# A change to a kernel

A Trainium2 kernel in raw Bass. Each change is traced through the code before it is run; then its result is given, and at the end why.

## The inputs

From the reference program:

~~~python
kernel_name = 'mk_sandwich_d1_jaxref_r4_e4b3e1'
~~~

The reference program's inputs, by name, type and shape:

~~~text
L0_attn_x: float32 [8, 512, 256]
L0_attn_W_qkv: float32 [768, 256]
L0_attn_W_o: float32 [256, 256]
L0_attn_W_LTM: float32 [16, 16, 16]
L0_attn_V_gs: float32 [16]
L0_attn_V_T0: float32 [16]
L0_attn_beta_tau: float32 [16]
L0_attn_beta_gm: float32 [16]
L0_attn_C_ch: float32 [16]
L0_attn_gamma: float32 [16]
L0_attn_alpha_ppd: float32 [1]
L0_attn_IC_threshold: float32 [1]
L0_ffn_W_fc: float32 [1024, 256]
L0_ffn_W_proj: float32 [256, 1024]
~~~

## The kernel

This version passes the check below. Parts that the changes do not touch are left out, as marked.

~~~python
from contextlib import ExitStack
import numpy as np
import concourse.bass as bass
from concourse import mybir
F32 = mybir.dt.float32
F32R = mybir.dt.float32r
BF16 = mybir.dt.bfloat16
ALU = mybir.AluOpType
ACT = mybir.ActivationFunctionType
AX = mybir.AxisListType
B, L, D, H, DK, F = 8, 512, 256, 16, 16, 1024
P = 128
# ... lines 13 to 25 left out
STEPS, BETA, THRESHOLD = 5, 0.9, 1.0
# ... lines 27 to 48 left out
def build(nc, x, w_qkv, w_o, w_fc, w_proj, w_ltm, head_params, shared_params, ident, head_mask, pick, out):
    ctx = ExitStack()
    with ctx:
# ... lines 52 to 72 left out
        gvt = sb("gvt", [P, HALVES])
        rch = sb("rch", [P, HALVES])
        ret = sb("ret", [P, HALVES * DK])
        coef = sb("coef", [P, HALVES * DK])
        wblk = sb("wblk", [P, HALVES, DK, HH])
        summer = sb("summer", [P, HALVES, 4, GRP, 4 * HH])
        eps_sb = sb("eps_sb", [P, 3])
        ksum = sb("ksum", [P, KT, H])
        stats = [sb(f"stats{i}", [P, TILES, 6]) for i in range(4)]
        moments = [sb(f"moments{i}", [P, TILES, 2]) for i in range(4)]
        dev = [sb(f"dev{i}", [P, TILES]) for i in range(4)]
        rdev = [sb(f"rdev{i}", [P, TILES]) for i in range(4)]
        nmr = sb("nmr", [P, TILES])
        squares = {n: sb(f"squares{n}", [P, TILES]) for n in (1, 2, 3, 4)}
        spread = {n: sb(f"spread{n}", [P, TILES]) for n in (1, 4)}
        twice_mean = sb("twice_mean", [P, TILES])
        eight = sb("eight", [P, TILES])
        tail_nmr = sb("tail_nmr", [P, TILES])
        passed = sb("passed", [P, TILES, D])
        total = {n: sb(f"total{n}", [P, TILES]) for n in (1, 4)}
        minus_mean = {4: sb("minus_mean4", [P, TILES])}
        minus_mean_x = [sb(f"minus_mean_x{i}", [P, TILES]) for i in range(3)]
        minus_half = sb("minus_half", [P, TILES])
        xa = sb("xa", [P, TILES, D])
        xf = sb("xf", [P, KT, L])
        xt = sb("xt", [P, 2, KT, L], F32R)
        kc = sb("kc", [P, L])
        ksq = sb("ksq", [P, L])
        kdev = sb("kdev", [P, TILES * HH])
        krd = sb("krd", [P, TILES * HH])
        krx = sb("krx", [P, TILES, DK, HH])
        kf = sb("kf", [P, L])
        qf = sb("qf", [P, HALVES, L])
        vf = sb("vf", [P, HALVES, L])
        vrep = sb("vrep", [P, NV, L])
        v_rows = nc.dram_tensor("v_rows", (2 * HALVES, P, L), F32, kind="Internal").ap()
        state = sb("state", [P, NS, 2, L])
        prod = sb("prod", [P, NZ, 2, L])
        yt = sb("yt", [P, HALVES, L])
        oo = sb("oo", [P, TILES, D])
        x1 = [sb(f"x1_{i}", [P, TILES, D]) for i in range(2)]
        x1f = sb("x1f", [P, KT, L])
        x1t = sb("x1t", [P, 2, KT, L], F32R)
        hr = sb("hr", [P, 2, L])
        ht = sb("ht", [P, FT, L])
        yf = sb("yf", [P, TILES, D])
        spk = sb("spk", [P, TILES, D])
        sign = sb("sign", [P, 2, STEPS, 2, D], BF16)
        drive_sb = sb("drive_sb", [P, STEPS])
        ident_b = sb("ident_b", [P, P], BF16)
        wfc_raw = ht[:, :, :].rearrange("p f l -> p (f l)")[:, 0:KT * F].rearrange("p (t n) -> p t n", t=KT)
        wqkv_raw = state[:, :, :, :].rearrange("p z i l -> p (z i l)")[:, 0:KT * 3 * D].rearrange(
            "p (t n) -> p t n", t=KT)
        p_u = [ps(f"p_u{i}", [P, L]) for i in range(NU)]
        p_k = ps("p_k", [P, L])
        p_y = ps("p_y", [P, L])
# ... lines 129 to 135 stand in the diff
            k_proj k_sq k_var k_dev k_rdev k_spread k_scale k_done k_bank  v_proj v_done  q_proj q_done
            v_out hebb_done state_done prod_done sum_done y_done
            o_proj o_done n2_var n2_dev n2_step n2_done x1_done
            n3_var n3_dev n3_step n3_done  x1_turned x1t_done x1t_high x1t_low
            up_done relu_done h_done down_done yf_done
            sign_done count_done spk_done n4_stats n4_mean n4_var n4_dev n4_step n4_offset n4_done pool_step res_done
            tail_out tail_x1 tail_var2 tail_dev2 tail_var3 tail_dev3 tail_n3 tail_turned tail_high tail_low tail_up tail_relu tail_h
            tail_down tail_prod tail_var4 tail_dev4 tail_offset tail_norm4 tail_sum tail_res tail_step""".split()}
        v_in = [sem(f"v_in{i}") for i in range(NV)]
        def at(value):
            return max(value, 0) if isinstance(value, int) else value
        def run(iteration):
            iteration(0, True, False, False, True)
            iteration(1, True, True, False, True)
            iteration(2, True, True, True, True)
            for g in range(3, B - 1):
                iteration(g, True, True, True, True)
            iteration(B - 1, True, True, True, False)
        def tokens(u):
            return slice(u * P, (u + 1) * P)
        def heads_inside(a):
            return a.rearrange("(h e) n -> e h n", e=DK)
        def heads_first(w):
            return w.rearrange("p (c h e) -> p c h e", h=HH, e=DK)
        def heads_last(w):
            return w.rearrange("p (c e h) -> p c h e", h=HH, e=DK)
        def by_tile(a, b):
            return a[b * L:(b + 1) * L, :].rearrange("(u p) d -> p u d", p=P)
        LAST = B - 1
        def pair_cols(pair):
            return slice(2 * pair * P, 2 * (pair + 1) * P)
        def part(bank, i):
            return bank[:, i * D:(i + 1) * D]
        turn_bank = [p_a, p_y]
        TAIL_SET = {2: 1, 3: 2, 4: 1}
        up_bank = [p_u[2], p_k, p_u[0], p_u[1]]
        down_bank = [p_a, p_y, p_u[2], p_k]
        PASSES = ((0, 0), (0, 1), (1, 0))
        block = ctx.enter_context(nc.Block())
        @block.sync
        def _(sp):
            w_rows = w_qkv.rearrange("(t p) n -> p t n", p=P)
            sp.dma_start(xa[:, :, :], by_tile(x, 0)).then_inc(S["x_in"], 16)
            sp.dma_start(ident_sb[:, :], ident).then_inc(S["tables_in"], 16)
            sp.dma_start(wqkv_raw[:, :, 2 * D:3 * D], w_rows[:, :, 2 * D:3 * D]).then_inc(S["wv_in"], 16)
            sp.dma_start(wqkv_raw[:, :, 0:2 * D], w_rows[:, :, 0:2 * D]).then_inc(S["wkq_in"], 16)
            sp.dma_start(wfc_raw, w_fc.rearrange("(t p) n -> p t n", p=P)).then_inc(S["weights_in"], 16)
            sp.dma_start(wo_sb[:, :, :], w_o.rearrange("(t p) n -> p t n", p=P)).then_inc(S["weights_in"], 16)
            sp.dma_start(wproj_sb[:, :, :], w_proj.rearrange("(t p) n -> p t n", p=P)).then_inc(S["weights_in"], 16)
            def load_x(b):
                sp.wait_ge(S["xt_turned"], at(KT * b))
                sp.dma_start(xa[:, :, :], by_tile(x, b)).then_inc(S["x_in"], 16)
            def store_v(b, half):
                sp.wait_ge(S["v_done"], at(2 * b + half + 1))
                sp.dma_start(v_rows[(2 * b + half) % 4], vf[:, half, :]).then_inc(S["v_out"], 16)
            def spread_v(b, s):
                half, features = step_features(s)
                if s % HS == 0:
                    sp.wait_ge(S["v_out"], 16 * (2 * b + half + 1))
                for i, d in enumerate(features):
                    n = 2 * (SLOTS * b + s) + i
                    sp.wait_ge(S["hebb_done"], at(n - NV + 1))
                    rows = v_rows[(2 * b + half) % 4, d * HH:(d + 1) * HH, :]
                    sp.dma_start(vrep[:, n % NV, :], rows.unsqueeze(0).broadcast_to([DK, HH, L])).then_inc(
                        v_in[n % NV], 16)
            def store_out(b):
                sp.wait_ge(S["res_done"], at(b + 1))
                sp.dma_start(by_tile(out, b), x1[b % 2][:, :, :]).then_inc(S["out_done"], 16)
            def load_again(b):
                sp.wait_ge(S["out_done"], at(16 * (b - 1)))
                sp.dma_start(x1[b % 2][:, :, :], by_tile(x, b)).then_inc(S["again_in"], 16)
            load_x(1)
            store_v(0, 0)
            for g in range(B):
                for s in range(SLOTS):
                    spread_v(g, s)
                    if s == 4: store_v(g, 1)
                    if s == 2 and g >= 3: store_out(g - 3)
# ... lines 214 to 220 stand in the diff
            store_out(B - 2)
            for u in range(TILES):
                if u < TILES - 1:
                    sp.wait_ge(S["tail_sum"], u + 1)
                else:
                    sp.wait_ge(S["tail_res"], 1)
                row = LAST * L + u * P
                sp.dma_start(out[row:row + P, :], xa[:, u, :]).then_inc(S["out_done"], 16)
            sp.wait_ge(S["out_done"], 16 * (LAST + TILES))
        @block.tensor
        def _(pe):
            def turn_x(b, t):
                pe.wait_ge(S["k_done"], at(2 * b))
                pe.wait_ge(S["xt_done"], at(KT * b + t))
                pe.wait_ge(S["n1_done"], at(TILES * (b + 1)))
                for u in range(TILES):
                    last = pe.transpose(p_a[:, tokens(u)], xa[:, u, t * P:(t + 1) * P], ident_sb[:, :])
                last.then_inc(S["xt_turned"], 1)
            def project(b, first_col, done, bank=p_a):
                for t in range(KT):
                    for i, j in PASSES:
                        last = pe.matmul(bank[:, :], wqkv_s[:, i, t, first_col:first_col + P], xt[:, j, t, :],
                                         start=(t == i == j == 0), stop=(t == KT - 1 and i == 1))
                last.then_inc(S[done], 1)
            def project_v(b, half):
                pe.wait_ge(S["xt_low"], at(KT * (b + 1)))
                pe.wait_ge(S["k_done"], at(2 * b + half))
                if half == 0: pe.wait_ge(S["x1t_done"], at(KT * (b - 1) - 1))
                project(b, 2 * D + half * P, "v_proj")
            def project_k(b, half):
                pe.wait_ge(S["v_done"], at(2 * b + half + 1))
                project(b, D + half * P, "k_proj")
            def project_q(b, half):
                pe.wait_ge(S["k_dev"], at(2 * b + half + 1))
                project(b, half * P, "q_proj")
            def key_variance(b, half):
                pe.wait_ge(S["k_sq"], at(2 * b + half + 1))
                for u in range(TILES):
                    last = pe.matmul(p_a[:, u * HH:(u + 1) * HH], ksq[:, u * P:(u + 1) * P], mean_sb[:, :],
                                     start=True, stop=True)
                last.then_inc(S["k_var"], 1)
            def key_scale(b, half):
                pe.wait_ge(S["k_spread"], at(2 * b + half + 1))
                if b > 0 or half > 0: pe.wait_ge(S["q_done"], 2 * b + half + 1)
                for u in range(TILES):
                    scale = krx[:, u, :, :].rearrange("p e h -> p (e h)")
                    last = pe.transpose(p_a[:, tokens(u)], scale, ident_sb[:, :])
                last.then_inc(S["k_scale"], 1)
            def sums(b, m):
                half, dl = m // 4, m % 4
                if dl == 0:
                    pe.wait_ge(S["y_done"], at(2 * b + half))
                    pe.wait_ge(S["q_done"], at(2 * b + half + 1))
                    pe.matmul(p_y[:, :], wblk[:, half, :, :].rearrange("p d h -> p (d h)"), qf[:, half, :],
                              start=True, stop=False, skip_group_check=True)
                if b == LAST and m == HS - 1:
                    pe.wait_ge(S["prod_done"], SLOTS * B - 1)
# ... lines 278 to 310 left out
            def turn_x1(b, t):
                pe.wait_ge(S["n3_done"], at(TILES * (b + 1)))
                pe.wait_ge(S["k_done"], min(2 * (b + 2), 2 * B))
                pe.wait_ge(S["xt_done"], min(KT * (b + 3), KT * B))
# ... lines 315 to 362 left out
            pe.wait_ge(S["wv_in"], 16)
            column_means(p_u[0][:, 0:D], wqkv_raw[:, :, 2 * D:3 * D], "wv_mean")
            pe.wait_ge(S["wkq_in"], 16)
            column_means(p_u[1][:, 0:2 * D], wqkv_raw[:, :, 0:2 * D], "wkq_mean")
            pe.wait_ge(S["tables_in"], 32)
# ... lines 368 to 378 left out
            def iteration(g, now, before, two_before, after):
                b, b1, b2 = g + 1, g - 1, g - 2
                for s in range(SLOTS):
                    if g == 0 and s == 1:
                        pe.wait_ge(S["weights_in"], 48)
# ... lines 384 to 392 left out
                    if before and s in (0, 1): sums(b1, 6 + s)
                    if now and s >= 4 and s % 2 == 0: sums(g, (s - 4) // 2)
                    if now:
                        if s == 0: project_v(g, 1)
                        if s == 1: project_k(g, 1)
                        if s == 1 and two_before: up(b2, 7)
                        if s == 2: key_variance(g, 1)
                    if before and s == 2:
# ... lines 401 to 405 left out
                    if two_before and 3 <= s < 7: down(b2, s - 3, before)
# ... lines 407 to 412 left out
                    if two_before and s == 8: count_spikes(b2, 0)
                    if two_before and after and s == 10: count_spikes(b2, 1)
                    if before and s == 9:
                        turn_x1(b1, 0)
                        turn_x1(b1, 1)
                    if after and not before and s == 11: key_variance(b, 0)
                    if after and not before and s == 13: key_scale(b, 0)
                    if before and after:
# ... lines 421 to 440 left out
            def tail_out(pair):
                pe.wait_ge(S["y_done"], 2 * B)
# ... lines 443 to 483 left out
        def _(act):
            act.dma_start(wt[:, :], heads_inside(w_ltm)).then_inc(S["params_in"], 16)
            act.dma_start(hp[:, :, :].rearrange("p n t -> p (n t)"),
                          heads_inside(head_params.rearrange("p n t -> p (n t)"))).then_inc(S["params_in"], 16)
            act.dma_start(shp[:, :], shared_params).then_inc(S["params_in"], 16)
            act.dma_start(mask_sb[:, :], heads_inside(head_mask)).then_inc(S["tables_in"], 16)
            act.wait_ge(S["setup_ready"], 1)
            nc.scalar.activation(zt[:, :], absv[:, :], ACT.Exp, scale=-1.0).then_inc(S["setup_exp"], 1)
            def deviation(n, b):
                act.wait_ge(S[f"n{n}_var"], at(b + 1))
                eps = eps_sb[:, 0:1] if n < 4 else eps_sb[:, 2:3] if b == LAST - 1 else eps_sb[:, 1:2]
                nc.scalar.activation(dev[n - 1][:, :], squares[n][:, :], ACT.Sqrt, bias=eps, scale=1.0 / D).then_inc(
                    S[f"n{n}_dev"], 1)
            def total_x(b):
                act.wait_ge(S["x_in"], 16 * (b + 1))
                for u in range(TILES):
                    last = nc.scalar.activation(passed[:, u, :], xa[:, u, :], ACT.Identity, accum_out=total[1][:, u:u + 1])
# ... lines 501 to 504 left out
            def squares_x(b):
                act.wait_ge(S["n1_mean"], b + 1)
                for u in range(TILES):
                    last = nc.scalar.activation(passed[:, u, :], xa[:, u, :], ACT.Square, bias=minus_mean_x[b % 3][:, u:u + 1],
# ... lines 509 to 524 left out
            def norm1(b):
                norm(1, b, xa, xa, "x_in", 16 * (b + 1))
# ... lines 527 to 566 left out
            def squares_x1(b):
                act.wait_ge(S["n1_mean"], b + 1)
                act.wait_ge(S["x1_done"], b + 1)
                for u in range(TILES):
                    last = nc.scalar.activation(passed[:, u, :], x1[b % 2][:, u, :], ACT.Square,
                                                bias=minus_mean_x[b % 3][:, u:u + 1], accum_out=squares[3][:, u:u + 1])
                last.then_inc(S["n3_var"], 1)
# ... lines 574 to 589 left out
            def signs(b, pair, first=0, count=STEPS):
                act.wait_ge(S["yf_done"], at(TILES * b + 2 * (pair + 1)))
                act.wait_ge(S["count_done"], at(2 * (b - 1) + pair + 1))
                for j in range(first, first + count):
                    last = nc.scalar.activation(sign[:, pair, j, :, :], yf[:, 2 * pair:2 * pair + 2, :], ACT.Sign,
                                                bias=drive_sb[:, j:j + 1], scale=BELOW_ONE)
                if first + count == STEPS: last.then_inc(S["sign_done"], 1)
# ... lines 597 to 628 left out
                S["n1_mean"], 1)
            norm1(0)
            act.wait_ge(S["wv_centred"], 1)
            nc.scalar.copy(wqkv_s[:, 0, :, 2 * D:3 * D], wqkv_raw[:, :, 2 * D:3 * D]).then_inc(S["wv_high"], 1)
            copy_xt(0, 0)
            copy_xt(0, 1)
            act.wait_ge(S["wkq_centred"], 1)
            for t in range(KT):
                last = nc.scalar.copy(heads_last(wqkv_s[:, 0, t, D:2 * D]), heads_first(wqkv_raw[:, t, D:2 * D]))
            last.then_inc(S["wk_high"], 1)
            for t in range(KT):
                last = nc.scalar.copy(heads_last(wqkv_s[:, 0, t, 0:D]), heads_first(wqkv_raw[:, t, 0:D]))
            last.then_inc(S["wq_high"], 1)
            copy(p_c[0][:, :], vf[:, 0, :], "v_proj", 1, "v_done")
            square_k(0, 0)
            key_deviation(0, 0)
            spread_k(0, 0)
            act.wait_ge(S["setup_ready"], 2)
            nc.scalar.activation(ret[:, :], goc[:, :], ACT.Exp, scale=-1.0)
            nc.scalar.activation(signm[:, :], marg[:, :], ACT.Tanh).then_inc(S["setup_exp"], 1)
            copy(p_c[1][:, :], qf[:, 0, :], "q_proj", 1, "q_done")
            def iteration(g, now, before, two_before, after):
                b, b1, b2 = g + 1, g - 1, g - 2
                for s in range(SLOTS):
                    if g == 0 and s in (3, 4):
                        copy(p_c[s - 3][:, :], hr[:, s - 3, :], "wide_mean", s - 2, "wide_copied")
                    if g == 0 and s == 9:
                        act.wait_ge(S["wide_centred"], 2)
                        nc.scalar.copy(wfc_s[:, 0, :, :], wfc_raw).then_inc(S["wide_high"], 1)
                    if g == 0 and s == 15: centre_out()
                    if s == 0:
                        if after: total_x(b)
                        if now: copy_v(g, 1)
                        if two_before: hidden(b2, 6)
                    if s == 1:
                        if now: square_k(g, 1)
                        if two_before: hidden(b2, 7)
                    if s == 2:
                        if before: copy_y(b1, 1)
                        if now: key_deviation(g, 1)
                        if after:
                            squares_x(b)
                            deviation(1, b)
                    if s == 3:
                        if before:
                            copy_o(b1, 0)
                            copy_o(b1, 1)
                        if now: copy_q(g, 1)
                        if before:
                            squares_o(b1)
                            deviation(2, b1)
                    if s == 4:
                        if now: spread_k(g, 1)
                        if after: norm1(b)
                        if two_before: copy_yf(b2, 0)
                    if s == 5:
# ... lines 685 to 699 stand in the diff
                        if before: norm(3, b1, x1[b1 % 2], oo, "x1_done", b1 + 1)
                    if s == 9:
                        if two_before and after: total_count(b2, 0)
                        if two_before and not after: copy_count(b2, 0)
                        if before:
                            copy_x1t(b1, 0)
                            copy_x1t(b1, 1)
                        if two_before and after: signs(b2, 1, 0, 2)
                        if two_before and not after: signs(b2, 1)
                    if s == 10:
                        if after: copy_v(b, 0)
                        if two_before and after: signs(b2, 1, 2, 3)
                        if after: square_k(b, 0)
                        if two_before and after:
                            squares_count(b2, 0)
                            total_count(b2, 1)
                            squares_count(b2, 1)
                        if not after:
                            hidden(b1, 0)
                            hidden(b1, 1)
                    if s == 11:
                        if now: copy_y(g, 0)
                        if two_before and after: deviation(4, b2)
                        if after: key_deviation(b, 0)
                        if before and after:
                            hidden(b1, 0)
                            hidden(b1, 1)
                        if before: hidden(b1, 2)
                        if not after: hidden(b1, 3)
                    if s == 12 and not after:
                        hidden(b1, 4)
                        hidden(b1, 5)
                    if s == 13:
                        if after:
                            copy_q(b, 0)
                            spread_k(b, 0)
                        if before and after:
                            hidden(b1, 3)
                            hidden(b1, 4)
                        if not after:
                            hidden(b1, 6)
                            hidden(b1, 7)
                            copy_count_last()
                    if s == 14 and two_before and after: norm4(b2)
                    if before and after and s == 15: hidden(b1, 5)
                    if not after:
                        if s == 15: copy_yf(b1, 0)
            run(iteration)
            def tail_deviation(n, first, count, number):
                act.wait_ge(S[f"tail_var{n}"], number)
                tiles = slice(first, first + count)
                eps = eps_sb[:, 2:3] if n == 4 else eps_sb[:, 0:1]
                k = TAIL_SET[n]
                nc.scalar.activation(dev[k][:, tiles], moments[k][:, tiles, 1], ACT.Sqrt, bias=eps).then_inc(
                    S[f"tail_dev{n}"], 1)
            def tail_norm4(u):
# ... lines 756 to 768 left out
            deviation(4, LAST - 2)
# ... lines 770 to 781 left out
            deviation(4, LAST - 1)
# ... lines 783 to 787 left out
        def _(dve):
# ... lines 789 to 806 left out
            def scales(n, b):
                dve.wait_ge(S[f"n{n}_dev"], at(b + 1))
                dve.wait_ge(S[f"n{n}_done"], at(TILES * b))
                v.reciprocal(rdev[n - 1][:, :], dev[n - 1][:, :]).then_inc(S[f"n{n}_step"], 1)
            def mean_out():
                dve.wait_ge(S["weights_in"], 48)
# ... lines 813 to 852 left out
            dve.wait_ge(S["params_in"], 48)
# ... lines 854 to 860 left out
            statistics(1, 0, xa, "x_in", 16)
            moments_of(1, 0)
            scales(1, 0)
# ... lines 864 to 873 left out
            dve.wait_ge(S["tables_in"], 32)
            dve.wait_ge(S["wkq_in"], 16)
# ... lines 876 to 889 left out
            def low_weights(first_col, high, low):
                cols = slice(first_col, first_col + D)
                dve.wait_ge(S[high], 1)
                for t in range(KT):
                    last = v.tensor_tensor(heads_last(wqkv_s[:, 1, t, cols]), heads_first(wqkv_raw[:, t, cols]),
                                           heads_last(wqkv_s[:, 0, t, cols]).bitcast(F32), ALU.subtract)
                last.then_inc(S[low], 1)
            def series(*terms):
                for n in terms:
                    step(v.scalar_tensor_tensor(t2[:, :], t2[:, :], 1.0 / n, t1[:, :], ALU.add, ALU.mult))
            series(13, 11)
            low_weights(D, "wk_high", "wk_low")
            series(9)
            low_weights(0, "wq_high", "wq_low")
            series(7, 5, 3)
            step(v.scalar_tensor_tensor(t2[:, :], t2[:, :], 1.0, t0[:, :], ALU.add, ALU.mult))
            step(v.tensor_scalar(t2[:, :], t2[:, :], 2.0, None, ALU.mult))
            step(v.scalar_tensor_tensor(sp_v[:, :], vn[:, :], 0.0, t2[:, :], ALU.max, ALU.add))
            step(v.reciprocal(rch[:, :], hp[:, 4, :]))
            for half in range(HALVES):
                hs = slice(half * DK, (half + 1) * DK)
                step(v.tensor_scalar(t0[:, hs], sp_v[:, hs], hp[:, 2, half:half + 1], None, ALU.mult))
                v.tensor_scalar(goc[:, hs], t0[:, hs], rch[:, half:half + 1], None, ALU.mult)
                last = v.tensor_scalar(marg[:, hs], t0[:, hs], shp[:, 1:2], shp[:, 0:1], ALU.subtract, ALU.mult)
            last.then_inc(S["setup_ready"], 1)
            key_reciprocal(0, 0)
            step(v.tensor_scalar(t1[:, :], zt[:, :], 1.0, None, ALU.add))
            step(v.reciprocal(t1[:, :], t1[:, :]))
            step(v.scalar_tensor_tensor(t2[:, :], vn[:, :], 0.0, zt[:, :], ALU.is_ge, ALU.max))
            step(v.tensor_tensor(t1[:, :], t1[:, :], t2[:, :], ALU.mult))
            norm_k(0, 0)
            dve.wait_ge(S["setup_exp"], 2)
            def tables():
                for half in range(HALVES):
                    hs = slice(half * DK, (half + 1) * DK)
                    step(v.scalar_tensor_tensor(t0[:, hs], sp_v[:, hs], hp[:, 3, half:half + 1], t1[:, hs], ALU.mult,
                                                ALU.mult))
                for half in range(HALVES):
                    hs = slice(half * DK, (half + 1) * DK)
                    step(v.scalar_tensor_tensor(coef[:, hs], signm[:, hs], hp[:, 5, half:half + 1], t0[:, hs], ALU.mult,
                                                ALU.mult))
                mask = mask_sb[:, :].unsqueeze(1)
                for half in range(HALVES):
                    hs = slice(half * DK, (half + 1) * DK)
                    v.tensor_tensor(wblk[:, half, :, :], mask.broadcast_to([P, DK, HH]),
                                    wt[:, hs].unsqueeze(2).broadcast_to([P, DK, HH]), ALU.mult)
                    for dl in range(4):
                        by_group = coef[:, hs].rearrange("p (g l) -> p g l", g=GRP)[:, :, dl]
                        last = v.tensor_tensor(summer[:, half, dl, :, dl * HH:(dl + 1) * HH],
                                               mask.broadcast_to([P, GRP, HH]),
                                               by_group.unsqueeze(2).broadcast_to([P, GRP, HH]), ALU.mult)
                last.then_inc(S["tables_done"], 1)
            def iteration(g, now, before, two_before, after):
                b, b1, b2 = g + 1, g - 1, g - 2
                for s in range(SLOTS):
                    first = s % HS == 0
# ... lines 946 to 961 stand in the diff
                    if after and s == 15: norm_k(b, 0)
            run(iteration)
            tail_steps = [0]
            def tail_step(ins):
                tail_steps[0] += 1
                ins.then_inc(S["tail_step"], 1)
                dve.wait_ge(S["tail_step"], tail_steps[0])
            def tail_moments(n, first, count, srcs):
                k = TAIL_SET[n]
                for u, src in zip(range(first, first + count), srcs):
                    last = v.bn_stats(stats[k][:, u, :], src)
                tail_step(last)
                for u in range(first, first + count):
                    last = v.bn_aggr(moments[k][:, u, :], stats[k][:, u, :])
                last.then_inc(S[f"tail_var{n}"], 1)
            def tail_reciprocal(n, first, count, number):
                dve.wait_ge(S[f"tail_dev{n}"], number)
                tiles = slice(first, first + count)
                k = TAIL_SET[n]
                tail_step(v.reciprocal(rdev[k][:, tiles], dev[k][:, tiles]))
            def tail_attention_moments(pair):
                dve.wait_ge(S["tail_out"], pair + 1)
                dve.wait_ge(S["n2_var"], LAST)
                tail_moments(2, 2 * pair, 2, [part(p_u[pair], i) for i in range(2)])
# ... lines 986 to 992 stand in the diff
                                                  xa[:, u, :], ALU.mult, ALU.add)
                last.then_inc(S["tail_x1"], 1)
                dve.wait_ge(S["tail_x1"], pair + 1)
                dve.wait_ge(S["n3_var"], LAST)
                tail_moments(3, 2 * pair, 2, [xa[:, 2 * pair + i, :] for i in range(2)])
            def tail_norm3(pair):
                dve.wait_ge(S["n3_done"], TILES * LAST)
                tail_reciprocal(3, 2 * pair, 2, pair + 1)
                dve.wait_ge(S["x1_turned"], KT * LAST)
                for u in (2 * pair, 2 * pair + 1):
                    last = v.tensor_scalar(oo[:, u, :], xa[:, u, :], rdev[2][:, u:u + 1], None, ALU.mult)
                last.then_inc(S["tail_n3"], 1)
            def tail_low(pair):
                dve.wait_ge(S["tail_high"], pair + 1)
                dve.wait_ge(S["up_done"], FT * LAST)
                v.tensor_tensor(x1t[:, 1, :, pair_cols(pair)],
                                turn_bank[pair][:, :].rearrange("p (t l) -> p t l", t=KT),
                                x1t[:, 0, :, pair_cols(pair)].bitcast(F32), ALU.subtract).then_inc(S["tail_low"], 1)
            def tail_square(n):
                dve.wait_ge(S["tail_relu"], n + 1)
                dve.wait_ge(S["down_done"], TILES * LAST)
                v.tensor_tensor(ht[:, n, :], up_bank[n % 4][:, :], hr[:, n % 2, :], ALU.mult).then_inc(S["tail_h"], 1)
            def last_read():
                dve.wait_ge(S["state_done"], 2 * SLOTS * B)
                dve.wait_ge(S["sum_done"], HS * LAST + HS - 2)
                dve.wait_ge(S["q_done"], 2 * B)
                s = SLOTS - 1
                v.tensor_tensor(prod[:, s % NZ, :, :], state[:, s % NS, :, :],
                                qf[:, s // HS, :].unsqueeze(1).broadcast_to([P, 2, L]), ALU.mult).then_inc(
                    S["tail_prod"], 1)
            def count_rest(pair, j):
                tiles = slice(2 * pair, 2 * pair + 2)
                if j == 0:
                    dve.wait_ge(S["yf_done"], TILES * (LAST - 1) + 2 * (pair + 1))
                    dve.wait_ge(S["res_done"], LAST - 1)
                    tail_step(v.tensor_scalar(spk[:, tiles, :], yf[:, tiles, :], DRIVES[0], None, ALU.is_gt))
                    return
                last = v.scalar_tensor_tensor(spk[:, tiles, :], yf[:, tiles, :], DRIVES[j], spk[:, tiles, :], ALU.is_gt,
                                              ALU.add)
                if j < STEPS - 1:
                    tail_step(last)
                else:
                    last.then_inc(S["spk_done"], 1)
            def tail_count(u):
                dve.wait_ge(S["tail_down"], u + 1)
                drive = down_bank[u][:, 0:D]
                tail_step(v.tensor_scalar(yf[:, u, :], drive, DRIVES[0], None, ALU.is_gt))
                for j in range(1, STEPS):
                    tail_step(v.scalar_tensor_tensor(yf[:, u, :], drive, DRIVES[j], yf[:, u, :], ALU.is_gt, ALU.add))
            def tail_spikes(u):
                tail_moments(4, u, 1, [yf[:, u, :]])
                tail_reciprocal(4, u, 1, u + 1)
                mean, scale = moments[1][:, u, 0:1], rdev[1][:, u:u + 1]
                if u < TILES - 1:
                    v.scalar_tensor_tensor(tail_nmr[:, u:u + 1], mean, -1.0, scale, ALU.mult, ALU.mult).then_inc(
                        S["tail_offset"], 1)
                else:
                    tail_step(v.tensor_scalar(yf[:, u, :], yf[:, u, :], mean, scale, ALU.subtract, ALU.mult))
                    v.tensor_tensor(xa[:, u, :], xa[:, u, :], yf[:, u, :], ALU.add).then_inc(S["tail_res"], 1)
# ... lines 1052 to 1054 left out
            scales(4, LAST - 2)
# ... lines 1056 to 1070 left out
            scales(4, LAST - 1)
# ... lines 1072 to 1076 left out
        def _(pool):
# ... lines 1078 to 1086 left out
            def add_attention(b):
                pool.wait_ge(S["n2_done"], at(TILES * (b + 1)))
                pool.wait_ge(S["again_in"], at(16 * (b + 1)))
                p.tensor_tensor(x1[b % 2][:, :, :], x1[b % 2][:, :, :], oo[:, :, :], ALU.add).then_inc(S["x1_done"], 1)
            def add_feed_forward(b):
                pool.wait_ge(S["n4_done"], at(TILES * (b + 1)))
                p.tensor_tensor(x1[b % 2][:, :, :], x1[b % 2][:, :, :], spk[:, :, :], ALU.add).then_inc(S["res_done"], 1)
            def rest(value, high, low, ready, count, done):
                pool.wait_ge(S[ready], at(count))
                p.tensor_tensor(low, value, high.bitcast(F32), ALU.subtract).then_inc(S[done], 1)
            def low_x(b, t):
                rest(xf[:, t, :], xt[:, 0, t, :], xt[:, 1, t, :], "xt_high", KT * b + t + 1, "xt_low")
            def low_x1(b, t):
                rest(x1f[:, t, :], x1t[:, 0, t, :], x1t[:, 1, t, :], "x1t_high", KT * b + t + 1, "x1t_low")
            rest(wqkv_raw[:, :, 2 * D:3 * D], wqkv_s[:, 0, :, 2 * D:3 * D], wqkv_s[:, 1, :, 2 * D:3 * D], "wv_high", 1,
                 "wv_low")
            steps = [0]
            def step(ins):
                steps[0] += 1
                ins.then_inc(S["pool_step"], 1)
                pool.wait_ge(S["pool_step"], steps[0])
            def moments_of(n, b):
                pool.wait_ge(S["n4_stats"], b - LAST + 3)
                pool.wait_ge(S[f"n{n}_dev"], at(b))
                means = [stats[n - 1][:, :, i] for i in (1, 4)]
                sums = [stats[n - 1][:, :, i] for i in (2, 5)]
                if n == 4:
                    p.tensor_tensor(twice_mean[:, :], means[0], means[1], ALU.add)
                p.tensor_tensor(squares[n][:, :], sums[0], sums[1], ALU.add)
                step(p.tensor_tensor(spread[n][:, :], means[0], means[1], ALU.subtract))
                step(p.tensor_tensor(spread[n][:, :], spread[n][:, :], eight[:, :], ALU.mult))
                step(p.tensor_tensor(spread[n][:, :], spread[n][:, :], spread[n][:, :], ALU.mult))
                p.tensor_tensor(squares[n][:, :], squares[n][:, :], spread[n][:, :], ALU.add).then_inc(S[f"n{n}_var"], 1)
            def spike_offsets(b):
                pool.wait_ge(S["n4_step"], at(b + 1))
                pool.wait_ge(S["n4_done"], at(TILES * b))
                if b < LAST - 2:
                    p.tensor_tensor(nmr[:, :], minus_mean[4][:, :], rdev[3][:, :], ALU.mult).then_inc(S["n4_offset"], 1)
                    return
                step(p.tensor_tensor(twice_mean[:, :], twice_mean[:, :], minus_half[:, :], ALU.mult))
                p.tensor_tensor(nmr[:, :], twice_mean[:, :], rdev[3][:, :], ALU.mult).then_inc(S["n4_offset"], 1)
            pool.wait_ge(S["halves_set"], 1)
            low_x(0, 0)
            low_x(0, 1)
            def centre_wide(part):
                cols = slice(part * L, (part + 1) * L)
                pool.wait_ge(S["wide_copied"], part + 1)
                p.tensor_tensor(wfc_raw[:, :, cols], wfc_raw[:, :, cols],
                                hr[:, part, :].unsqueeze(1).broadcast_to([P, KT, L]), ALU.subtract).then_inc(
                    S["wide_centred"], 1)
            def low_wide(t, part):
                cols = slice(part * L, (part + 1) * L)
                rest(wfc_raw[:, t, cols], wfc_s[:, 0, t, cols], wfc_s[:, 1, t, cols], "wide_high", 1, "wide_low")
            def iteration(g, now, before, two_before, after):
                b, b1, b2 = g + 1, g - 1, g - 2
                for s in range(SLOTS):
                    if two_before and after and s == 14: spike_offsets(b2)
                    if not after and s == 9:
                        low_x1(b1, 0)
                        low_x1(b1, 1)
                    if s > 0 and now: read(g, s - 1)
# ... lines 1148 to 1154 stand in the diff
                        low_x1(b1, 1)
                    if two_before and after and s == 15: add_feed_forward(b2)
            run(iteration)
            for b in (LAST - 2, LAST - 1):
                moments_of(4, b)
                spike_offsets(b)
                add_feed_forward(b)
            for u in range(TILES - 1):
                pool.wait_ge(S["tail_norm4"], u + 1)
                p.tensor_tensor(xa[:, u, :], xa[:, u, :], yf[:, u, :], ALU.add).then_inc(S["tail_sum"], 1)
def constants():
    ident = np.eye(P, dtype=np.float32)
    head_of = np.arange(P) // DK
    head_mask = (head_of[:, None] == np.arange(HH)[None, :]).astype(np.float32)
    pick = np.zeros((P, DK, P), np.float32)
    for d in range(DK):
        pick[d * HH + head_of, d, np.arange(P)] = 1.0
    return ident, head_mask, pick
def kernel(**inputs):
    import concourse.bacc as _bacc
    from concourse import mybir as _mybir
    from concourse.bass_utils import run_bass_kernel_spmd as _run
    a = {k: np.asarray(v) for k, v in inputs.items()}
    def by_value_feature(w):
        return w.reshape(HALVES, HH, DK, -1).transpose(0, 2, 1, 3).reshape(D, -1)
    w_qkv = a["L0_attn_W_qkv"]
    w_qkv = np.concatenate([w_qkv[:2 * D], by_value_feature(w_qkv[2 * D:])]).T
    w_o = by_value_feature(a["L0_attn_W_o"].T)
    w_ltm = a["L0_attn_W_LTM"].reshape(HALVES, HH, DK, DK).transpose(1, 3, 0, 2).reshape(P, HALVES * DK)
    names = ["V_gs", "V_T0", "beta_tau", "beta_gm", "C_ch", "gamma"]
    by_head = np.stack([a["L0_attn_" + n].reshape(HALVES, HH).T for n in names], 1)
    head_params = np.repeat(by_head, DK, 0)
    shared = np.broadcast_to(np.concatenate([a["L0_attn_alpha_ppd"], a["L0_attn_IC_threshold"]])[None], (P, 2))
    ident, head_mask, pick = constants()
    given = {
        "x": a["L0_attn_x"].reshape(B * L, D), "w_qkv": w_qkv, "w_o": w_o, "w_fc": a["L0_ffn_W_fc"].T,
        "w_proj": a["L0_ffn_W_proj"].T, "w_ltm": w_ltm, "head_params": head_params, "shared_params": shared,
        "ident": ident, "head_mask": head_mask, "pick": pick,
    }
    nc = _bacc.Bacc("TRN2", target_bir_lowering=False, num_devices=1)
    arrays, args = {}, []
    for name, value in given.items():
        value = np.ascontiguousarray(value)
        arrays[f"in_{name}"] = value
        args.append(nc.dram_tensor(f"in_{name}", value.shape, _mybir.dt.from_np(value.dtype),
                                   kind="ExternalInput").ap())
    out = nc.dram_tensor("out", (B * L, D), _mybir.dt.float32, kind="ExternalOutput").ap()
    build(nc, *args, out)
    r = _run(nc, [arrays], core_ids=[0])
    return r.results[0]["out"].reshape(B, L, D)
~~~

## The check

Each version is built for the chip and then run in the instruction-level simulator with its race detector on. The run must end, and the outputs must be finite and agree with the reference within bounds. A version can fail by a data race, a semaphore race, a deadlock, NaN or inf, wrong values, a read of memory that it has not written, or a refusal by the build. The simulator fills memory that was never written with NaN and refuses most reads of bytes that still belong to an earlier tile.

## Change 1, to the kernel above

~~~diff
--- before.py
+++ after.py
@@ -129,7 +129,7 @@
         p_a = ps("p_a", [P, L])
         p_c = [ps(f"p_c{i}", [P, L]) for i in range(2)]
         S = {name: sem(name) for name in """
-            x_in wv_in wkq_in params_in tables_in weights_in again_in out_done
+            x_in wv_in wkq_in params_in tables_in weights_in again_in last_in out_done
             setup_ready setup_exp wv_high wv_low wk_high wk_low wq_high wq_low wide_high wide_low
             halves_set ones_ready wv_mean wv_centred wkq_mean wkq_centred wide_mean wide_copied wide_centred wo_mean wo_centred tables_done setup_step
             n1_stats n1_sum n1_mean n1_var n1_dev n1_step n1_done  xt_turned xt_done xt_high xt_low
@@ -214,7 +214,7 @@
                     if s == 5 and g >= 1: load_again(g - 1)
                     if s == 6 and g == LAST:
                         sp.wait_ge(S["xt_turned"], KT * B)
-                        sp.dma_start(xa[:, :, :], by_tile(x, LAST)).then_inc(S["again_in"], 16)
+                        sp.dma_start(xa[:, :, :], by_tile(x, LAST)).then_inc(S["last_in"], 16)
                     if s == 13 and g < B - 1: store_v(g + 1, 0)
                     if s == 12 and g < B - 2: load_x(g + 2)
             store_out(B - 3)
@@ -685,15 +685,16 @@
                         if before: norm(2, b1, oo, oo, "x1_done", b1)
                         if two_before:
                             copy_yf(b2, 1)
-                            signs(b2, 0)
+                            signs(b2, 0, 0, 1)
                     if s == 6:
+                        if before:
+                            squares_x1(b1)
+                            deviation(3, b1)
                         if two_before: copy_yf(b2, 2)
                     if s == 7:
                         if now: copy_key(g)
-                        if before:
-                            squares_x1(b1)
-                            deviation(3, b1)
                         if after: copy_xt(b, 0)
+                        if two_before: signs(b2, 0, 1, 4)
                     if s == 8:
                         if after: copy_xt(b, 1)
                         if two_before: copy_yf(b2, 3)
@@ -946,16 +947,16 @@
                     if now and not first: hebbian(g, s, 0)
                     if s > 0 and now: scan(g, s - 1, 1)
                     if s == 0 and before: scan(b1, SLOTS - 1, 1)
-                    if before and s == 8: scales(3, b1)
                     if now:
                         if first: hebbian(g, s, 0)
                         hebbian(g, s, 1)
                         scan(g, s, 0)
                     if g == 0 and s == 1: tables()
-                    if after and s == 3: scales(1, b)
                     if now and s == 4: key_reciprocal(g, 1)
+                    if after and s == 4: scales(1, b)
                     if before and s == 5: scales(2, b1)
                     if now and s == 6: norm_k(g, 1)
+                    if before and s == 8: scales(3, b1)
                     if two_before and after and s == 13: scales(4, b2)
                     if g == 0 and s == 13: mean_out()
                     if after and s == 13: key_reciprocal(b, 0)
@@ -986,7 +987,7 @@
             def tail_attention(pair):
                 dve.wait_ge(S["n2_done"], TILES * LAST)
                 tail_reciprocal(2, 2 * pair, 2, pair + 1)
-                dve.wait_ge(S["again_in"], 16 * B)
+                dve.wait_ge(S["last_in"], 16)
                 for i in range(2):
                     u = 2 * pair + i
                     last = v.scalar_tensor_tensor(xa[:, u, :], part(p_u[pair], i), rdev[1][:, u:u + 1],
@@ -1148,7 +1149,7 @@
                     if g == 0 and s in (5, 6): centre_wide(s - 5)
                     if g == 0 and 10 <= s < 14: low_wide((s - 10) // 2, s % 2)
                     if s == 0 and before: read(b1, SLOTS - 1)
-                    if before and s == 6: add_attention(b1)
+                    if before and s == 5: add_attention(b1)
                     if after and s in (7, 9): low_x(b, (s - 7) // 2)
                     if before and after and s == 10:
                         low_x1(b1, 0)
~~~

### Trace

1. The diff, hunk by hunk.
- Hunk 1 adds the semaphore `last_in`.
- Hunk 2: the reload of `xa` at `g == LAST`, `s == 6` increments `last_in` by 16 instead of `again_in`.
- Hunk 3, ScalarE: `signs(b2, 0)` is split into step 0 at s=5 and steps 1 to 4 at s=7; `squares_x1(b1)` and `deviation(3, b1)` move from s=7 to s=6. Touches `sign`, `yf`, `passed`, `squares[3]`, `dev[2]`, `x1`, `sign_done`, `n3_var`, `n3_dev`.
- Hunk 4, VectorE: `scales(3, b1)` moves to the end of s=8; `scales(1, b)` moves from s=3 to s=4, behind `key_reciprocal(g, 1)`. Touches `rdev[0]`, `rdev[2]`, `n1_step`, `n3_step`, `k_rdev`.
- Hunk 5: `tail_attention` waits for `last_in >= 16` instead of `again_in >= 128`.
- Hunk 6, GpSimd: `add_attention(b1)` moves from s=6 to s=5. Touches `x1`, `oo`, `x1_done`.

2. `last_in` and `again_in`. One DMA now feeds `last_in`, so 16 means `xa` has landed. `again_in` keeps `load_again(0..6)`, 112 in total, and its largest wait is `16 * (6 + 1)` = 112 in `add_attention(6)`. The dropped wait for 128 also covered `load_again(6)` into `x1[0]`; `tail_attention` touches only `xa`, `p_u` and `rdev[1]`. One semaphore more stays below the 256 on the core, of which some are reserved.

3. The split of `signs`. The call `(0, 1)` writes `sign[:, 0, 0]` with no increment, since 0 + 1 is not 5. The call `(1, 4)` writes j = 1 to 4 and increments `sign_done` because 1 + 4 = 5. The count per batch is unchanged and both calls carry the `yf_done` and `count_done` waits. PE's `count_spikes(b2, 0)` at s=8 gets its signal at ScalarE s=7, behind `copy_key(g)` and `copy_xt(b, 0)`. Where PE issues `key_scale(g, 1)` and `turn_x(b, 0)` is left out.

4. Hunk 4 together with the ScalarE order at s=4: does `spread_k` need what `key_reciprocal` produces? ScalarE at s=4 runs `if now: spread_k(g, 1)` and then `if after: norm1(b)`. The bodies of `spread_k`, `key_reciprocal` and `norm` are left out. The printed names form the chain `k_dev`, `k_rdev`, `k_spread`, so the visible direction is VectorE to ScalarE.
- VectorE's new order at s=4 is `key_reciprocal(g, 1)`, then `scales(1, b)`.
- ScalarE consumes in the same order: `spread_k`, then `norm1`.
- `scales(1, b)` waits for `n1_dev >= b + 1`, given at ScalarE s=2, and `n1_done >= TILES * b`, given one iteration earlier. For g=0 these are 2 and 4; for g=6 they are 8 and 28.
- `key_deviation(g, 1)` also runs at ScalarE s=2.

Before the change ScalarE's s=4 already could not pass `spread_k` until VectorE's s=4 extras. The move adds one instruction behind that point and no new cycle.

5. Hunks 3 and 6 together: can ScalarE stall at s=6 on something that needs ScalarE later? `squares_x1(b1)` waits `act.wait_ge(S["x1_done"], b + 1)`. For g=1 this is 1, given by `add_attention(0)` at GpSimd s=5, which waits for:
- `n2_done >= 4`, from `norm(2, b1, ...)` at ScalarE s=5, ahead of s=6. That follows `scales(2, b1)` at VectorE s=5.
- `again_in >= 16`, from `load_again(0)` at SP s=5, behind `spread_v(g, 5)`.
- GpSimd's own earlier `read(g, 4)`, which depends on VectorE's scans of slot 4; `scan(g, 4, 1)` is issued at VectorE s=5.

6. The SP path in step 5. With `SLOTS` = 16 (s runs to 15) and `HS` = 8 (`sums(b1, 6 + s)` ends at `HS - 1`), `spread_v(g, 5)` has n = 32g + 10 and 32g + 11 and waits for `hebb_done >= n - NV + 1`. The passing code needs this satisfiable before `hebbian(g, 5, ·)` consumes those slots, so it needs only earlier hebbian steps. Ahead of it, `store_v(g, 1)` at s=4 waits for `v_done >= 2g + 2`, from `copy_v(g, 1)` at ScalarE s=0. `load_again(g - 1)` waits for `out_done >= 16 * (g - 2)`, which covers `store_out(g - 3)` issued at s=2: 16 for g=3, 80 for g=7. None of these rests on ScalarE s=6 or later.

7. The VectorE path in step 5. VectorE's slots up to 5 need GpSimd's reads of earlier slots. PE's slots 3 to 6 hold `down(b2, s - 3, before)`. `copy_yf(b2, 2)` now sits behind `squares_x1` at s=6. With g=2, PE's `down(0, 2)` at s=5 precedes it. Could a PE instruction that waits for `copy_yf(b2, 2)` stand ahead of a matmul needed by VectorE slot 5? Such a matmul would have to be issued behind PE's s=6 work. VectorE s=5 ends in `scales(2, b1)`, and ScalarE's `norm(2)` at s=5 preceded `copy_yf(b2, 2)` in the passing order. So VectorE's whole s=5 already completed without `copy_yf(b2, 2)`; otherwise the passing version would have hung. `read(g, 4)` needs no more than VectorE s=5 and earlier sums. The wait lines of `down` and `read` are left out; the printed order shows no cycle.

8. Data hazards of the earlier `add_attention`. It reads `oo` after `n2_done` and `x1[b % 2]` after `again_in`. The reload is ordered after the store of batch b − 2, which followed `res_done`. At the wait for `16 * (b + 1)` the next `load_again` is an iteration away, issued behind `spread_v` waits on later hebbian steps. Moving the wait one slot earlier widens that distance. `norm(3, b1, x1[b1 % 2], oo, "x1_done", b1 + 1)` overwrites `oo` only after `x1_done`.

9. `squares[3]`, `dev[2]`, `passed`. `deviation(3, b1)` waits for `n3_var >= b + 1`, the increment on the last square. The previous reader of `dev[2]` is `scales(3, b1 - 1)`, whose result ScalarE's `norm(3)` consumed at s=8 of the previous iteration. `passed` is written on ScalarE only in the printed lines. Its new neighbours `norm(2)`, `copy_yf` and `signs` do not name it there, and `squares_x1` opens with two waits. `minus_mean_x[b % 3]` is covered by `n1_mean >= b + 1`.

10. `scales(3, b1)` at the end of s=8. It waits for `n3_dev >= b1 + 1` from ScalarE s=6 and `n3_done` from the previous batch. Now VectorE's `hebbian(g, 8, ·)` and `scan(g, 8, 0)` come first. They need, through `copy_key(g)`, `kf` from `norm_k(g, 1)` at VectorE s=6, which follows `k_scale`, and `vrep` for half 1. `copy_key(g)` is at ScalarE s=7, behind `squares_x1`; that needs VectorE only through s=5 (step 7), so `copy_key(g)` can still be reached. ScalarE's `norm(3)` at s=8 follows `copy_xt(b, 1)` and `copy_yf(b2, 3)`. A hang through PE needs the matmuls that slot 8 depends on to sit behind `turn_x1` at PE s=9, which waits for `n3_done`; those lines are left out, and the slot numbering puts them earlier.

11. Weighing. No printed line shows a race, a changed count or a cycle. The residual risk is a deadlock through unprinted PE waits in steps 7 and 10. The riskiest new access is the read of `x1[b % 2]` at ScalarE s=6, closed by `act.wait_ge(S["x1_done"], b + 1)`. The version is expected to pass.

Verdict before the run: it passes the check (chance of passing: 77 in 100).

### Result

The version passed the check. It also gave the right result on a Trainium2 chip.

## Why change 1 passed

A near version failed with a semaphore race:

~~~text
SemaphoreRace: Pool (I-6838) waits for semaphore $106 again_in >= 112, which can be met by SP (I-615) (incremented it to 112) and also by SP (I-621) (incremented it to 128): on hardware the wait may pass after either.
~~~

From that version to this one:

~~~diff
--- before.py
+++ after.py
@@ -130,5 +130,5 @@
         p_c = [ps(f"p_c{i}", [P, L]) for i in range(2)]
         S = {name: sem(name) for name in """
-            x_in wv_in wkq_in params_in tables_in weights_in again_in out_done
+            x_in wv_in wkq_in params_in tables_in weights_in again_in last_in out_done
             setup_ready setup_exp wv_high wv_low wk_high wk_low wq_high wq_low wide_high wide_low
             halves_set ones_ready wv_mean wv_centred wkq_mean wkq_centred wide_mean wide_copied wide_centred wo_mean wo_centred tables_done setup_step
@@ -215,5 +215,5 @@
                     if s == 6 and g == LAST:
                         sp.wait_ge(S["xt_turned"], KT * B)
-                        sp.dma_start(xa[:, :, :], by_tile(x, LAST)).then_inc(S["again_in"], 16)
+                        sp.dma_start(xa[:, :, :], by_tile(x, LAST)).then_inc(S["last_in"], 16)
                     if s == 13 and g < B - 1: store_v(g + 1, 0)
                     if s == 12 and g < B - 2: load_x(g + 2)
@@ -988,5 +988,5 @@
                 dve.wait_ge(S["n2_done"], TILES * LAST)
                 tail_reciprocal(2, 2 * pair, 2, pair + 1)
-                dve.wait_ge(S["again_in"], 16 * B)
+                dve.wait_ge(S["last_in"], 16)
                 for i in range(2):
                     u = 2 * pair + i
~~~

The weak place is `add_attention(6)` at `g == LAST`. It waits for `again_in >= 16 * (6 + 1)` = 112 before GpSimd adds `oo` into `x1[0]`.

In the near version SP fed `again_in` twice in adjacent slots: `load_again(6)` at `s == 5` and the reload of `xa` at `s == 6`. They are the seventh and eighth increments of 16, which matches I-615 (to 112) and I-621 (to 128). Between them stand only `spread_v`'s `hebb_done` waits and `xt_turned >= KT * B`; no printed wait covers the first DMA's completion.

The message gives the rule: a wait must not be one that can be met by one increment and also by another, so that on hardware it may pass after either. The Trainium skill, "DMA: Bandwidth & Descriptors", agrees. With two DMAs in flight on one semaphore, the later one's engine completions can fill the count before the earlier data has landed. `x1[0]` could then be read stale on a chip (not run).

The line `then_inc(S["last_in"], 16)` closes this. `again_in` now has seven loads, 112 in total, so 112 requires all of them. `dve.wait_ge(S["last_in"], 16)` is met only by the `xa` load.

The original kernel also shared `again_in` and passed, with `add_attention` at `s == 6`. No printed line orders the two DMAs there; what protected it is left out.

The trace in hindsight. Step 2 decided it: seven loads give 112, equal to the largest wait. It treated this as bookkeeping and never asked what sharing `again_in` risked. Step 8 weighed only the next `load_again`, and step 11 ranked the `x1` read at ScalarE s=6 above the semaphore split.

Step 2 is false in "touches only `xa`, `p_u` and `rdev[1]`". `tail_attention` also reads `dev[1]` and writes `stats[2]` and `moments[2]`. None is `x1`, so the conclusion stands.

Steps 3, 4, 7 and 10 rested on left-out lines, and steps 4 and 10 guessed the key chain from names. The simulator run and the chip run ended, which settles the deadlock doubts of steps 7 and 10 for those runs.

To carry over. When a wait on a DMA semaphore moves, list every DMA that increments that semaphore, including one-off loads in the last iteration. Check that no later DMA can be in flight and fill the count that the wait attributes to an earlier one.
